# A change to a kernel

A Trainium2 kernel in Tile for eight cores. Each change is traced through the code before it is run; then its result is given, and at the end why.

## The inputs

From the reference program:

~~~python
kernel_name = 'mk_sandwich_d1_jaxref_r8_c86aa6'
~~~

The reference program's inputs, by name, type and shape, before any split over the cores:

~~~text
L0_attn_x: bfloat16 [32, 256, 128]
L0_attn_wqkv: bfloat16 [128, 384]
L0_attn_wo: bfloat16 [128, 128]
L0_ffn_router_w: bfloat16 [4, 128, 4]
L0_ffn_router_b: bfloat16 [4, 4]
L0_ffn_ln_g: bfloat16 [4, 4, 128]
L0_ffn_ln_b: bfloat16 [4, 4, 128]
L0_ffn_w1: bfloat16 [4, 4, 128, 512]
L0_ffn_b1: bfloat16 [4, 4, 512]
L0_ffn_w2: bfloat16 [4, 4, 512, 128]
L0_ffn_b2: bfloat16 [4, 4, 128]
~~~

## The kernel

This version passes the check below. Lines that stand in the diff are not repeated here, as marked.

~~~python
import numpy as np
import ml_dtypes
import concourse.bass as bass
import concourse.tile as tile
from concourse import mybir
F32 = mybir.dt.float32
BF16 = mybir.dt.bfloat16
OP = mybir.AluOpType
AF = mybir.ActivationFunctionType
AX = mybir.AxisListType.X
EPS = 1e-5
# ... lines 12 to 18 stand in the diff
    keep = np.arange(P)[None, :] >= m
    mask = keep.astype(np.float32)
# ... lines 21 to 80 stand in the diff
            if l == 0:
                for t in range(4):
                    nc.sync.dma_start(
# ... lines 84 to 105 stand in the diff
        )
        wq_v = wqkv[:, 0:128].rearrange("p (g j d) -> p g j d", g=4, j=4)
        pq_v = pcw[:, 0:128].rearrange("p (g j d) -> p g j d", g=4, j=4)
        wqz_v = wqz[:].rearrange("p v (g j d) -> p v g j d", g=4, j=4)
        for j in range(4):
            nc.vector.scalar_tensor_tensor(
# ... lines 112 to 122 stand in the diff
            for t in range(n):
                nc.vector.bn_stats(st[:, t, :], src(t))
                nc.vector.bn_aggr(mv[:, t, :], st[:, t, :])
            return mv
        def rstd_of(mv, n, tagp):
            ve = sp.tile([P, n], F32, name="ve", tag="ve" + tagp)
            rstd = sp.tile([P, n], F32, name="rstd", tag="rs" + tagp)
# ... lines 130 to 159 stand in the diff
                        start=True, stop=True,
                    )
                dst = qz[:, :, 2 * jj : 2 * jj + 2, :].rearrange("p t j n -> p j t n")
                if jj == 0:
# ... lines 164 to 174 stand in the diff
                else:
                    nc.tensor.matmul(pv[:, 128:256], xT[:, t, :], wkv[:, 128:256], start=True, stop=True)
                nc.scalar.activation(
# ... lines 178 to 447 stand in the diff
~~~

## The check

Each version is built for the chip and then run in the instruction-level simulator with its race detector on. The run must end, and the outputs must be finite and agree with the reference within bounds. A version can fail by a data race, a semaphore race, a deadlock, NaN or inf, wrong values, a read of memory that it has not written, or a refusal by the build. The simulator fills memory that was never written with NaN and refuses most reads of bytes that still belong to an earlier tile. Tile gives a tile its slot at its first write; tiles of one tag take their slots in the order in which the code first writes them, while other ready work may be reordered; a deadlock over slots is found when the kernel is built. The race detector takes semaphore waits and drains, with what follows from them, as order. Queue order serves between TensorE's matmuls and transposes, except in the row-tile case below; on another engine it does not order a compute instruction's write after an earlier compute instruction's read, whatever the distance. It also counts as data races, when nothing orders them, two engines on one PSUM bank and 32-partition quadrant, reads included; two matmuls from different row tiles of one tiling mode into one bank and quadrant; and two Pool instructions in which different Q7 cores both read or both write the same 16 partitions, the cores being counted from each operand's start partition. A wait on an engine's compute instruction covers its earlier compute instructions. Most reads of SBUF or PSUM bytes last written under another tensor's name are refused, padding included.

## Change 1, to the kernel above

~~~diff
--- before.py
+++ after.py
@@ -12,7 +12,14 @@
 L, E, H, F = 4, 4, 128, 512
 P = 128
 def input_shard_spec():
-    return {"L0_attn_x": (("core_a", "core_b", "hbm"), None, None)}
+    c8 = ("core_a", "core_b", "hbm")
+    return {
+        "L0_attn_x": (c8, None, None),
+        "L0_ffn_w1": (("core_a", "core_b"), "hbm", None, None),
+        "L0_ffn_b1": (("core_a", "core_b"), "hbm", None),
+        "L0_ffn_ln_g": (("core_a", "core_b"), "hbm", None),
+        "L0_ffn_ln_b": (("core_a", "core_b"), "hbm", None),
+    }
 def _consts():
     ident = np.eye(P, dtype=np.float32)
     m = np.arange(P)[:, None]
@@ -21,60 +28,74 @@
     neg = np.where(keep, 0.0, -1e38).astype(np.float32)
     bd = (np.arange(16)[None, :] == (m // 8)).astype(np.float32)
     bd = np.repeat(bd, 9, axis=1)
-    cat = np.concatenate([ident, mask, neg, bd], axis=1)
+    cat = np.concatenate([mask, neg, bd], axis=1)
     thr = np.zeros((P, 16), np.float32)
     for e in range(4):
         for f in range(4):
             thr[:, e * 4 + f] = -1e-37 if f < e else 0.0
-    return cat.astype(ml_dtypes.bfloat16), thr
+    return ident.astype(ml_dtypes.bfloat16), cat.astype(ml_dtypes.bfloat16), thr
 def kernel(tc, ins, outs):
     nc = tc.nc
     x_in = ins["L0_attn_x"]
     out = outs[0]
-    cat_np, thr_np = _consts()
+    id_np, cat_np, thr_np = _consts()
     NC_ = cat_np.shape[1]
     with (
         tc.sbuf_pool(name="const", bufs=1) as cp,
         tc.sbuf_pool(name="work", bufs=2) as wp,
-        tc.sbuf_pool(name="small", bufs=4) as sp,
-        tc.psum_pool(name="ps", bufs=2) as pp,
+        tc.sbuf_pool(name="small", bufs=6) as sp,
+        tc.psum_pool(name="psb", bufs=2) as ppb,
+        tc.psum_pool(name="psm", bufs=4) as ppm,
     ):
+        def big(shape, name):
+            return ppb.tile(shape, F32, name=name, tag="big")
+        def one(shape, name, dt=F32):
+            return ppm.tile(shape, dt, name=name, tag="m")
         xnat = cp.tile([P, 8, H], BF16, name="xnat")
         xv = x_in.rearrange("b (t p) h -> p (b t) h", p=P)
-        xres = [cp.tile([P, 4, H], BF16, name=f"xres{a}") for a in range(2)]
-        xrv = x_in.rearrange("b n h -> (b n) h").rearrange("(a p s) h -> a p s h", a=2, s=4)
+        xres = cp.tile([P, 4, 2, H], BF16, name="xres")
+        ident = cp.tile([P, P], BF16, name="ident")
         cat = cp.tile([P, NC_], BF16, name="cat")
         wqkv = cp.tile([P, 3 * H], BF16, name="wqkv")
         wo = cp.tile([P, H], BF16, name="wo")
         thr = cp.tile([P, 16], F32, name="thr")
         rw = cp.tile([P, L, E], BF16, name="rw")
         rb = cp.tile([P, L * E], BF16, name="rb")
-        gb = cp.tile([32, H], BF16, name="gb")
-        b1s = cp.tile([P, F], BF16, name="b1s")
+        gb = cp.tile([4, H], BF16, name="gb")
+        b1bc = cp.tile([P, 2, F], BF16, name="b1bc")
         b2p = cp.tile([P, L, 4, H], BF16, name="b2p")
-        w1r = [cp.tile([P, E, F], BF16, name=f"w1r{l}") for l in range(L)]
+        w1r = cp.tile([P, 2, F], BF16, name="w1r")
         w2 = [cp.tile([P, E, 4, H], BF16, name=f"w2_{l}") for l in range(L)]
+        nc.scalar.dma_start(ident[:], nc.inline_tensor(id_np, name="id_c")[:, :])
         nc.sync.dma_start(xnat[:, 0:4, :], xv[:, 0:4, :])
         nc.scalar.dma_start(wqkv[:], ins["L0_attn_wqkv"][:, :])
-        nc.scalar.dma_start(cat[:], nc.inline_tensor(cat_np, name="cat_c")[:, :])
+        nc.sync.dma_start(cat[:], nc.inline_tensor(cat_np, name="cat_c")[:, :])
         nc.sync.dma_start(xnat[:, 4:8, :], xv[:, 4:8, :])
-        nc.gpsimd.memset(b1s[:], 0.0)
-        nc.vector.memset(b2p[:], 0.0)
-        nc.gpsimd.dma_start(gb[0:16, :], ins["L0_ffn_ln_g"].rearrange("l e h -> (l e) h"))
-        nc.gpsimd.dma_start(gb[16:32, :], ins["L0_ffn_ln_b"].rearrange("l e h -> (l e) h"))
-        nc.gpsimd.dma_start(b1s[0:16, :], ins["L0_ffn_b1"].rearrange("l e f -> (l e) f"))
-        nc.sync.dma_start(xres[0][:], xrv[0])
-        nc.sync.dma_start(w1r[0][:], ins["L0_ffn_w1"][0].rearrange("e h f -> h e f"))
-        nc.scalar.dma_start(wo[:], ins["L0_attn_wo"][:, :])
-        nc.gpsimd.dma_start(rw[:], ins["L0_ffn_router_w"].rearrange("l h e -> h l e"))
+        nc.sync.dma_start(gb[0:2, :], ins["L0_ffn_ln_g"].rearrange("l e h -> (l e) h"))
+        nc.sync.dma_start(gb[2:4, :], ins["L0_ffn_ln_b"].rearrange("l e h -> (l e) h"))
+        nc.sync.dma_start(w1r[:], ins["L0_ffn_w1"].rearrange("l e h f -> h (l e) f"))
+        nc.gpsimd.dma_start(
+            b1bc[:].rearrange("p a f -> p (a f)"),
+            ins["L0_ffn_b1"].rearrange("l e f -> (l e f)").partition_broadcast(P),
+        )
+        nc.sync.dma_start(wo[:], ins["L0_attn_wo"][:, :])
+        nc.sync.dma_start(xres[:], x_in.rearrange("b (p s) h -> p b s h", s=2))
+        nc.sync.dma_start(thr[:], nc.inline_tensor(thr_np, name="thr_c")[:, :])
+        nc.sync.dma_start(rw[:], ins["L0_ffn_router_w"].rearrange("l h e -> h l e"))
         nc.gpsimd.dma_start(
             rb[:], ins["L0_ffn_router_b"].rearrange("l e -> (l e)").partition_broadcast(P)
         )
-        nc.gpsimd.dma_start(thr[:], nc.inline_tensor(thr_np, name="thr_c")[:, :])
-        nc.sync.dma_start(xres[1][:], xrv[1])
+        ones = cp.tile([P, P], BF16, name="ones")
+        nc.vector.memset(ones[:], 1.0)
+        mhalf = cp.tile([P, 8], F32, name="mhalf")
+        nc.vector.memset(mhalf[:], -0.5)
+        wqz = cp.tile([P, 4, P], BF16, name="wqz")
+        nc.gpsimd.memset(wqz[:], 0.0)
+        nc.gpsimd.memset(b2p[:], 0.0)
+        cmbp = [cp.tile([P, P], BF16, name=f"cmbp{a}") for a in range(3)]
+        for a in range(3):
+            nc.gpsimd.memset(cmbp[a][:], 0.0)
         for l in range(L):
-            if l > 0:
-                nc.sync.dma_start(w1r[l][:], ins["L0_ffn_w1"][l].rearrange("e h f -> h e f"))
             nc.sync.dma_start(
                 w2[l][:], ins["L0_ffn_w2"][l].rearrange("e (p c) h -> p e c h", c=4)
             )
@@ -84,22 +105,11 @@
                         b2p[4 * t : 4 * t + 4, :, t, :],
                         ins["L0_ffn_b2"].rearrange("l e h -> e l h"),
                     )
-        ident = cat[:, 0:128]
-        cmask = cat[:, 128:256]
-        nmask = cat[:, 256:384]
-        bdm = cat[:, 384:528]
-        ones = cp.tile([P, P], BF16, name="ones")
-        nc.gpsimd.memset(ones[:], 1.0)
-        mhalf = cp.tile([P, 8], F32, name="mhalf")
-        nc.gpsimd.memset(mhalf[:], -0.5)
-        wqz = cp.tile([P, 4, P], BF16, name="wqz")
-        nc.gpsimd.memset(wqz[:], 0.0)
-        cmbp = [cp.tile([P, P], BF16, name=f"cmbp{a}") for a in range(2)]
-        for a in range(2):
-            nc.gpsimd.memset(cmbp[a][:], 0.0)
-        nc.gpsimd.tensor_scalar(b1s[0:16, :], b1s[0:16, :], 1.0 / 128.0, 0.0, OP.mult, OP.add)
+        cmask = cat[:, 0:128]
+        nmask = cat[:, 128:256]
+        bdm = cat[:, 256:400]
         wkv = cp.tile([P, 256], BF16, name="wkv")
-        pcw = pp.tile([P, 384], F32, name="pcw", tag="y")
+        pcw = one([P, 384], "pcw")
         nc.tensor.matmul(pcw[:], ones[:], wqkv[:], start=True, stop=True)
         nc.vector.scalar_tensor_tensor(
             wkv[:], pcw[:, 128:384], -1.0 / 128.0, wqkv[:, 128:384], OP.mult, OP.add
@@ -112,11 +122,6 @@
                 wqz_v[:, j, :, j, :], pq_v[:, :, j, :], -1.0 / 128.0, wq_v[:, :, j, :],
                 OP.mult, OP.add,
             )
-        woc = cp.tile([P, H], BF16, name="woc")
-        wos = cp.tile([P, 1], F32, name="wos")
-        nc.vector.tensor_reduce(wos[:], wo[:], AX, OP.add)
-        nc.vector.tensor_scalar(wos[:], wos[:], -1.0 / 128.0, None, OP.mult)
-        nc.vector.tensor_scalar(woc[:], wo[:], wos[:], None, OP.add)
         def bn(src, n, tagp):
             st = sp.tile([P, n, 6], F32, name="st", tag="st" + tagp)
             mv = sp.tile([P, n, 2], F32, name="mv", tag="mv" + tagp)
@@ -130,30 +135,34 @@
             nc.gpsimd.tensor_scalar(ve[:], mv[:, :, 1], 1.0, EPS, OP.mult, OP.add)
             nc.gpsimd.tensor_tensor(rstd[:], ve[:], mhalf[:, 0:n], OP.pow)
             return ve, rstd
-        x1 = [cp.tile([P, 4, H], F32, name=f"x1_{a}") for a in range(2)]
-        X = [cp.tile([P, 4, H], F32, name=f"X{a}") for a in range(2)]
-        first = {}
-        def attn(a):
-            hs = slice(4 * a, 4 * a + 4)
+        x1 = cp.tile([P, 8, H], F32, name="x1")
+        X = cp.tile([P, 8, H], F32, name="X")
+        f_mup = cp.tile([P, 8], F32, name="f_mup")
+        f_r = cp.tile([P, 8], F32, name="f_r")
+        f_std = cp.tile([P, 8], F32, name="f_std")
+        f_nstd = cp.tile([P, 8], F32, name="f_nstd")
+        woc = cp.tile([P, H], BF16, name="woc")
+        def prep_wo():
+            wos = cp.tile([P, 1], F32, name="wos")
+            nc.vector.tensor_reduce(wos[:], wo[:], AX, OP.add)
+            nc.vector.tensor_scalar(wos[:], wos[:], -1.0 / 128.0, None, OP.mult)
+            nc.vector.tensor_scalar(woc[:], wo[:], wos[:], None, OP.add)
+        def prep(a):
             xT = wp.tile([P, 4, P], BF16, name="xT")
-            tp = pp.tile([P, 4, P], BF16, name="tp", tag="misc")
+            tp = one([P, 4, P], "tp", BF16)
             for t in range(4):
-                nc.tensor.transpose(tp[:, t, :], xnat[:, 4 * a + t, :], ident)
+                nc.tensor.transpose(tp[:, t, :], xnat[:, 4 * a + t, :], ident[:])
             nc.scalar.activation(xT[:], tp[:], AF.Copy)
             mv = bn(lambda t: xnat[:, 4 * a + t, :], 4, "a")
             ve, r = rstd_of(mv, 4, "a")
-            r2 = sp.tile([P, 4], F32, name="r2")
-            nc.vector.reciprocal(r2[:], ve[:])
-            se = sp.tile([P, 4], F32, name="se")
-            nc.vector.scalar_tensor_tensor(se[:], ve[:], EPS, r[:], OP.mult, OP.mult)
             xs = xT[:].rearrange("p t n -> p (t n)")
             kT = wp.tile([P, 4, P], BF16, name="kT")
             qz = wp.tile([P, 4, 4, P], BF16, name="qz")
-            pk = pp.tile([P, 4, P], F32, name="pk", tag="misc")
+            pk = one([P, 4, P], "pk")
             nc.tensor.matmul(pk[:].rearrange("p t n -> p (t n)"), wkv[:, 0:128], xs, start=True, stop=True)
             nc.scalar.activation(kT[:], pk[:], AF.Relu)
             for jj in range(2):
-                pq = pp.tile([P, 2, 4, P], F32, name="pq", tag="big")
+                pq = big([P, 2, 4, P], "pq")
                 for j2 in range(2):
                     nc.tensor.matmul(
                         pq[:, j2].rearrange("p t n -> p (t n)"), wqz[:, 2 * jj + j2, :], xs,
@@ -164,11 +173,15 @@
                     nc.scalar.activation(dst, pq[:], AF.Relu)
                 else:
                     nc.vector.tensor_scalar(dst, pq[:], 0.0, None, OP.max)
+            r2 = sp.tile([P, 4], F32, name="r2")
+            nc.vector.reciprocal(r2[:], ve[:])
+            se = sp.tile([P, 4], F32, name="se")
+            nc.vector.scalar_tensor_tensor(se[:], ve[:], EPS, r[:], OP.mult, OP.mult)
             v1 = wp.tile([P, 4, 16, 9], BF16, name="v1")
             ktok = wp.tile([P, 2, P], BF16, name="ktok")
             nc.gpsimd.tensor_copy(v1[:, :, :, 8], r[:].unsqueeze(2).to_broadcast([P, 4, 16]))
             for t in range(4):
-                pv = pp.tile([P, 256], F32, name="pv", tag="y")
+                pv = one([P, 256], "pv")
                 if t % 2 == 0:
                     nc.tensor.matmul(pv[:], xT[:, t, :], wkv[:], start=True, stop=True)
                     nc.scalar.activation(ktok[:, t // 2, :], pv[:, 0:128], AF.Relu)
@@ -178,270 +191,294 @@
                     v1[:, t, :, 0:8], pv[:, 128:256].rearrange("p (h d) -> p h d", d=8),
                     AF.Copy, scale=r2[:, t : t + 1],
                 )
-            kv = wp.tile([P, 2, 144], BF16, name="kv")
-            pkv = pp.tile([P, 2, 144], F32, name="pkv", tag="y")
-            for b in range(2):
-                nc.tensor.matmul(
-                    pkv[:, b, :], ktok[:, b, :], v1[:, 2 * b].rearrange("p h e -> p (h e)"),
-                    start=True, stop=True,
-                )
-            nc.vector.tensor_tensor(kv[:], pkv[:], bdm.unsqueeze(1).to_broadcast([P, 2, 144]), OP.mult)
-            yT_ps = pp.tile([P, 4, P], BF16, name="yTp", tag="misc")
-            yn = wp.tile([P, 4, H], BF16, name="yn")
-            for b in range(2):
-                py = pp.tile([P, 2, 16, 9], F32, name="py", tag="y")
-                for i in range(2):
-                    t = 2 * b + i
-                    sT = wp.tile([P, 4, 4, P], BF16, name="sT")
-                    psd = pp.tile([P, 2, 512], F32, name="psd", tag="big")
-                    psa = pp.tile([P, 2, 512], F32, name="psa", tag="big")
-                    for g in range(2, 4):
+            return kT, qz, v1, ktok, se
+        def batch(a, b, pr):
+            kT, qz, v1, ktok, se = pr
+            kv = wp.tile([P, 144], BF16, name="kv")
+            py = None
+            yn = wp.tile([P, 2, H], BF16, name="yn")
+            for i in range(2):
+                t = 2 * b + i
+                sT = wp.tile([P, 4, 4, P], BF16, name="sT", bufs=3)
+                psa = big([P, 2, 512], "psa")
+                psd = big([P, 2, 512], "psd")
+                for g in range(2, 4):
+                    nc.tensor.matmul(
+                        psa[:, g - 2, :].rearrange("p (j n) -> p j n", n=P), ident[:],
+                        nmask.unsqueeze(1).to_broadcast([P, 4, P]),
+                        start=True, stop=False, skip_group_check=True,
+                    )
+                for g in range(4):
+                    ps = psd if g < 2 else psa
+                    nc.tensor.matmul(
+                        ps[:, g % 2, :], kT[32 * g : 32 * g + 32, t, :],
+                        qz[32 * g : 32 * g + 32, t].rearrange("p j n -> p (j n)"),
+                        start=(g < 2), stop=True, tile_position=(32 * g, 0),
+                        skip_group_check=True,
+                    )
+                nc.vector.tensor_tensor(
+                    sT[:, 0:2].rearrange("p g j n -> p (g j) n"),
+                    psd[:].rearrange("p g (j n) -> p (g j) n", n=P),
+                    cmask.unsqueeze(1).to_broadcast([P, 8, P]),
+                    OP.mult,
+                )
+                nc.scalar.activation(
+                    sT[:, 2:4].rearrange("p g j n -> p g (j n)"), psa[:], AF.Relu
+                )
+                if i == 0:
+                    pkv = one([P, 144], "pkv")
+                    nc.tensor.matmul(
+                        pkv[:], ktok[:, b, :], v1[:, 2 * b].rearrange("p h e -> p (h e)"),
+                        start=True, stop=True,
+                    )
+                    nc.vector.tensor_tensor(kv[:], pkv[:], bdm, OP.mult)
+                    py = one([P, 2, 16, 9], "py")
+                if i == 1:
+                    for j in range(4):
                         nc.tensor.matmul(
-                            psa[:, g - 2, :].rearrange("p (j n) -> p j n", n=P), ident,
-                            nmask.unsqueeze(1).to_broadcast([P, 4, P]),
-                            start=True, stop=False, skip_group_check=True,
+                            py[:, i].rearrange("p h e -> p (h e)"), qz[:, t, j, :], kv[:],
+                            start=(j == 0), stop=False, skip_group_check=True,
                         )
-                    for g in range(4):
-                        ps = psd if g < 2 else psa
-                        nc.tensor.matmul(
-                            ps[:, g % 2, :], kT[32 * g : 32 * g + 32, t, :],
-                            qz[32 * g : 32 * g + 32, t].rearrange("p j n -> p (j n)"),
-                            start=(g < 2), stop=True, tile_position=(32 * g, 0),
-                            skip_group_check=True,
-                        )
-                    nc.vector.tensor_tensor(
-                        sT[:, 0:2].rearrange("p g j n -> p (g j) n"),
-                        psd[:].rearrange("p g (j n) -> p (g j) n", n=P),
-                        cmask.unsqueeze(1).to_broadcast([P, 8, P]),
-                        OP.mult,
-                    )
-                    nc.scalar.activation(
-                        sT[:, 2:4].rearrange("p g j n -> p g (j n)"), psa[:], AF.Relu
-                    )
-                    if i == 1:
-                        for j in range(4):
-                            nc.tensor.matmul(
-                                py[:, i].rearrange("p h e -> p (h e)"), qz[:, t, j, :], kv[:, b, :],
-                                start=(j == 0), stop=False, skip_group_check=True,
-                            )
-                    for hh in range(16):
-                        nc.tensor.matmul(
-                            py[:, i, hh, :], sT[:, hh // 4, hh % 4, :], v1[:, t, hh, :],
-                            start=(i == 0), stop=True, skip_group_check=True,
-                        )
-                den = sp.tile([P, 2, 16], F32, name="den")
-                nc.vector.tensor_tensor(
-                    den[:], py[:, :, :, 8],
-                    se[:, 2 * b : 2 * b + 2].unsqueeze(2).to_broadcast([P, 2, 16]), OP.add,
-                )
-                nc.vector.reciprocal(den[:], den[:])
-                nc.vector.tensor_tensor(
-                    yn[:, 2 * b : 2 * b + 2, :].rearrange("p t (h d) -> p (t h) d", d=8),
-                    py[:].rearrange("p t h e -> p (t h) e")[:, :, 0:8],
-                    den[:].rearrange("p t h -> p (t h)").unsqueeze(2).to_broadcast([P, 32, 8]),
-                    OP.mult,
-                )
-                for i in range(2):
-                    nc.tensor.transpose(yT_ps[:, 2 * b + i, :], yn[:, 2 * b + i, :], ident)
-            yT = wp.tile([P, 512], BF16, name="yT")
-            nc.scalar.activation(yT[:], yT_ps[:].rearrange("p t n -> p (t n)"), AF.Copy)
-            yTs = yT[:].rearrange("p (n s) -> p s n", s=4)
-            po = pp.tile([P, 4, H], F32, name="po", tag="misc")
-            for s in range(4):
+                for hh in range(16):
+                    nc.tensor.matmul(
+                        py[:, i, hh, :], sT[:, hh // 4, hh % 4, :], v1[:, t, hh, :],
+                        start=(i == 0), stop=True, skip_group_check=True,
+                    )
+            den = sp.tile([P, 2, 16], F32, name="den")
+            nc.vector.tensor_tensor(
+                den[:], py[:, :, :, 8],
+                se[:, 2 * b : 2 * b + 2].unsqueeze(2).to_broadcast([P, 2, 16]), OP.add,
+            )
+            nc.vector.reciprocal(den[:], den[:])
+            nc.vector.tensor_tensor(
+                yn[:].rearrange("p t (h d) -> p (t h) d", d=8),
+                py[:].rearrange("p t h e -> p (t h) e")[:, :, 0:8],
+                den[:].rearrange("p t h -> p (t h)").unsqueeze(2).to_broadcast([P, 32, 8]),
+                OP.mult,
+            )
+            tp2 = one([P, 2, P], "yTp", BF16)
+            for i in range(2):
+                nc.tensor.transpose(tp2[:, i, :], yn[:, i, :], ident[:])
+            yT = wp.tile([P, 256], BF16, name="yT")
+            nc.scalar.activation(yT[:], tp2[:].rearrange("p t n -> p (t n)"), AF.Copy)
+            yTs = yT[:].rearrange("p (n s) -> p s n", s=2)
+            po = one([P, 2, H], "po")
+            for s in range(2):
                 nc.tensor.matmul(po[:, s, :], yTs[:, s, :], woc[:], start=True, stop=True)
-            mv = bn(lambda t: po[:, t, :], 4, "o")
-            ve, r = rstd_of(mv, 4, "o")
-            for s in range(4):
+            bb = 2 * a + b
+            sl = slice(2 * bb, 2 * bb + 2)
+            mv = bn(lambda t: po[:, t, :], 2, "o")
+            ve, r = rstd_of(mv, 2, "o")
+            for s in range(2):
                 nc.vector.scalar_tensor_tensor(
-                    x1[a][:, s, :], po[:, s, :], r[:, s : s + 1], xres[a][:, s, :],
+                    x1[:, 2 * bb + s, :], po[:, s, :], r[:, s : s + 1], xres[:, bb, s, :],
                     OP.mult, OP.add,
                 )
-            mv = bn(lambda t: x1[a][:, t, :], 4, "x")
-            ve = sp.tile([P, 2, 4], F32, name="ve2")
-            rr = sp.tile([P, 2, 4], F32, name="rr2")
+            mv = bn(lambda t: x1[:, 2 * bb + t, :], 2, "x")
+            ve = sp.tile([P, 2, 2], F32, name="ve2")
+            rr = sp.tile([P, 2, 2], F32, name="rr2")
             nc.gpsimd.tensor_scalar(ve[:, 0], mv[:, :, 1], 1.0 + EPS, EPS * EPS, OP.mult, OP.add)
             nc.gpsimd.tensor_scalar(ve[:, 1], mv[:, :, 1], 1.0, EPS, OP.mult, OP.add)
             nc.gpsimd.tensor_tensor(
                 rr[:].rearrange("p a b -> p (a b)"), ve[:].rearrange("p a b -> p (a b)"),
-                mhalf[:], OP.pow,
-            )
-            sq = sp.tile([P, 4], F32, name="sq")
+                mhalf[:, 0:4], OP.pow,
+            )
+            nc.gpsimd.tensor_copy(f_r[:, sl], rr[:, 0])
+            sq = sp.tile([P, 2], F32, name="sq")
             nc.gpsimd.tensor_tensor(sq[:], ve[:, 0], rr[:, 0], OP.mult)
-            mup = sp.tile([P, 4], F32, name="mup0")
-            nc.gpsimd.tensor_tensor(mup[:], mv[:, :, 0], sq[:], OP.subtract)
-            std = sp.tile([P, 4], F32, name="std0")
-            nc.gpsimd.tensor_tensor(std[:], sq[:], rr[:, 1], OP.mult)
-            mup0 = sp.tile([P, 4], F32, name="mup00")
-            nc.gpsimd.tensor_scalar(mup0[:], std[:], -1.0, 0.0, OP.mult, OP.add)
-            nmr = sp.tile([P, 4], F32, name="nmr")
+            nc.gpsimd.tensor_tensor(f_mup[:, sl], mv[:, :, 0], sq[:], OP.subtract)
+            nc.gpsimd.tensor_tensor(f_std[:, sl], sq[:], rr[:, 1], OP.mult)
+            nc.gpsimd.tensor_scalar(f_nstd[:, sl], f_std[:, sl], -1.0, 0.0, OP.mult, OP.add)
+            nmr = sp.tile([P, 2], F32, name="nmr")
             nc.gpsimd.tensor_tensor(nmr[:], mv[:, :, 0], rr[:, 1], OP.mult)
             nc.gpsimd.tensor_scalar(nmr[:], nmr[:], -1.0, 0.0, OP.mult, OP.add)
-            for s in range(4):
+            for s in range(2):
                 nc.gpsimd.tensor_scalar(
-                    X[a][:, s, :], x1[a][:, s, :], rr[:, 1, s : s + 1], nmr[:, s : s + 1],
+                    X[:, 2 * bb + s, :], x1[:, 2 * bb + s, :], rr[:, 1, s : s + 1], nmr[:, s : s + 1],
                     OP.mult, OP.add,
                 )
-            first[a] = (x1[a], mup, rr[:, 0], std, mup0)
-        w1f = [cp.tile([P, E, 4, P], BF16, name=f"w1f{l}") for l in range(L)]
-        gT = cp.tile([P, 16], F32, name="gT")
-        bT = cp.tile([P, 16], F32, name="bT")
+        w1m = cp.tile([P, 2, 4, P], BF16, name="w1m")
+        w1a = cp.tile([P, 8, 2, 4, P], BF16, name="w1a")
+        gT = cp.tile([P, 2], F32, name="gT")
+        bT = cp.tile([P, 2], F32, name="bT")
         cs = cp.tile([P, 16], F32, name="cs")
-        def fold_prep():
-            pgb = pp.tile([P, 32], BF16, name="pgb", tag="y")
-            nc.tensor.transpose(pgb[:], gb[:], ident[0:32, 0:32])
-            nc.vector.tensor_copy(gT[:], pgb[:, 0:16])
-            nc.vector.tensor_tensor(bT[:], pgb[:, 16:32], gT[:], OP.subtract)
+        def fold(cc, sem):
+            pgb = one([P, 4], "pgb", BF16)
+            nc.tensor.transpose(pgb[:], gb[:], ident[0:4, 0:4])
+            nc.vector.tensor_copy(gT[:], pgb[:, 0:2])
+            nc.vector.tensor_tensor(bT[:], pgb[:, 2:4], gT[:], OP.subtract)
             nc.vector.tensor_scalar(bT[:], bT[:], 1.0 / 128.0, None, OP.mult)
-            pcs = pp.tile([P, 16], F32, name="pcs", tag="y")
+            for k in range(2):
+                Cm = wp.tile([P, P], BF16, name="Cm")
+                nc.gpsimd.tensor_scalar(
+                    Cm[:], ident[:], gT[:, k : k + 1], bT[:, k : k + 1], OP.mult, OP.add
+                )
+                pf = one([P, F], "pf")
+                nc.tensor.matmul(pf[:], Cm[:], w1r[:, k, :], start=True, stop=True)
+                nc.vector.scalar_tensor_tensor(
+                    w1m[:, k],
+                    b1bc[:, k].rearrange("p (i c) -> p c i", c=4),
+                    1.0 / 128.0,
+                    pf[:].rearrange("p (i c) -> p c i", c=4),
+                    OP.mult, OP.add,
+                )
+            inc = cc.remote_dma_broadcast_einops(
+                w1a[:].rearrange("p r k c i -> p r (k c i)"),
+                w1m[:].rearrange("p k c i -> p (k c i)"), remote_sem=sem,
+                repeat="R p f -> S p R f",
+            )
+            cc.wait_inc(sem, inc, acquire=[w1a[:]])
+        def router_prep():
+            pcs = one([P, 16], "pcs")
             nc.tensor.matmul(pcs[:], ones[:], rw[:].rearrange("p l e -> p (l e)"), start=True, stop=True)
             nc.vector.tensor_copy(cs[:], pcs[:])
-        def fold(l):
-            for e in range(E):
-                le = l * E + e
-                Cm = wp.tile([P, P], BF16, name="Cm")
-                nc.gpsimd.tensor_scalar(
-                    Cm[:], ident, gT[:, le : le + 1], bT[:, le : le + 1], OP.mult, OP.add
-                )
-                pf = pp.tile([P, F], F32, name="pf", tag="misc")
-                nc.tensor.matmul(
-                    pf[:], ident[:, le : le + 1].to_broadcast([P, P]), b1s[:], start=True, stop=False
-                )
-                nc.tensor.matmul(pf[:], Cm[:], w1r[l][:, e, :], start=False, stop=True)
-                nc.any.tensor_copy(w1f[l][:, e], pf[:].rearrange("p (q c) -> p c q", c=4))
-        def step(a, l):
-            xh = X[a]
+        def step(t0, n, l, cmb):
+            src = x1 if l == 0 else X
+            ts = slice(t0, t0 + n)
             if l == 0:
-                src, mup, rstd, std, mup_l = first[a]
+                mup, rstd, std, mup_l = f_mup[:, ts], f_r[:, ts], f_std[:, ts], f_nstd[:, ts]
             else:
-                src = xh
-                mv = bn(lambda t: xh[:, t, :], 4, "m")
-                ve, r = rstd_of(mv, 4, "m")
+                mv = bn(lambda t: X[:, t0 + t, :], n, "m")
+                ve, r = rstd_of(mv, n, "m")
                 rstd = r[:]
-                std = sp.tile([P, 4], F32, name="std")
-                nc.gpsimd.tensor_tensor(std[:], ve[:], rstd, OP.mult)
-                mup = sp.tile([P, 4], F32, name="mup")
-                nc.gpsimd.tensor_tensor(mup[:], mv[:, :, 0], std[:], OP.subtract)
-                mup_l = mup
-            u = wp.tile([P, 4, H], BF16, name="u")
-            tp = pp.tile([P, 4, P], BF16, name="tpu", tag="misc")
-            for t in range(4):
+                std_t = sp.tile([P, n], F32, name="std")
+                nc.gpsimd.tensor_tensor(std_t[:], ve[:], rstd, OP.mult)
+                mup_t = sp.tile([P, n], F32, name="mup")
+                nc.gpsimd.tensor_tensor(mup_t[:], mv[:, :, 0], std_t[:], OP.subtract)
+                std = std_t[:]
+                mup = mup_l = mup_t[:]
+            u = wp.tile([P, n, H], BF16, name="u")
+            tp = one([P, n, P], "tpu", BF16)
+            for t in range(n):
                 nc.vector.tensor_scalar(
-                    u[:, t, :], src[:, t, :], mup[:, t : t + 1], rstd[:, t : t + 1],
+                    u[:, t, :], src[:, t0 + t, :], mup[:, t : t + 1], rstd[:, t : t + 1],
                     OP.subtract, OP.mult,
                 )
-                nc.tensor.transpose(tp[:, t, :], u[:, t, :], ident)
-            uT = wp.tile([P, 4, P], BF16, name="uT")
-            nc.scalar.activation(uT[:], tp[:], AF.Copy)
+                nc.tensor.transpose(tp[:, t, :], u[:, t, :], ident[:])
+            uT = wp.tile([P, n, P], BF16, name="uT")
+            nc.vector.tensor_copy(uT[:], tp[:])
             us = uT[:].rearrange("p t n -> p (t n)")
-            plg = pp.tile([P, 4, E], F32, name="plg", tag="misc")
-            for t in range(4):
+            plg = one([P, n, E], "plg")
+            for t in range(n):
                 nc.tensor.matmul(plg[:, t, :], uT[:, t, :], rw[:, l, :], start=True, stop=True)
-            lb = sp.tile([P, 4, E], F32, name="lb")
+            lb = sp.tile([P, n, E], F32, name="lb")
             nc.gpsimd.tensor_tensor(
-                lb[:], mup_l[:].unsqueeze(2).to_broadcast([P, 4, E]),
-                cs[:, 4 * l : 4 * l + 4].unsqueeze(1).to_broadcast([P, 4, E]), OP.mult,
+                lb[:], mup_l.unsqueeze(2).to_broadcast([P, n, E]),
+                cs[:, 4 * l : 4 * l + 4].unsqueeze(1).to_broadcast([P, n, E]), OP.mult,
             )
             nc.gpsimd.tensor_tensor(
-                lb[:], lb[:], rb[:, 4 * l : 4 * l + 4].unsqueeze(1).to_broadcast([P, 4, E]), OP.add
-            )
-            lg = sp.tile([P, 4, E], F32, name="lg")
-            nc.vector.tensor_tensor(
-                lg[:], plg[:], std[:].unsqueeze(2).to_broadcast([P, 4, E]), OP.mult
+                lb[:], lb[:], rb[:, 4 * l : 4 * l + 4].unsqueeze(1).to_broadcast([P, n, E]), OP.add
+            )
+            lg = sp.tile([P, n, E], F32, name="lg")
+            nc.vector.tensor_tensor(
+                lg[:], plg[:], std.unsqueeze(2).to_broadcast([P, n, E]), OP.mult
             )
             nc.vector.tensor_tensor(lg[:], lg[:], lb[:], OP.add)
-            D = sp.tile([P, 4, E, E], F32, name="D")
-            nc.vector.tensor_tensor(
-                D[:], lg[:].unsqueeze(2).to_broadcast([P, 4, E, E]),
-                lg[:].unsqueeze(3).to_broadcast([P, 4, E, E]), OP.subtract,
+            D = sp.tile([P, n, E, E], F32, name="D")
+            nc.vector.tensor_tensor(
+                D[:], lg[:].unsqueeze(2).to_broadcast([P, n, E, E]),
+                lg[:].unsqueeze(3).to_broadcast([P, n, E, E]), OP.subtract,
             )
             nc.vector.tensor_tensor(
                 D[:], D[:],
-                thr[:].rearrange("p (e f) -> p e f", f=E).unsqueeze(1).to_broadcast([P, 4, E, E]),
+                thr[:].rearrange("p (e f) -> p e f", f=E).unsqueeze(1).to_broadcast([P, n, E, E]),
                 OP.is_gt,
             )
-            rank = sp.tile([P, 4, E], F32, name="rank")
+            rank = sp.tile([P, n, E], F32, name="rank")
             nc.vector.tensor_reduce(rank[:], D[:], AX, OP.add)
-            msk = sp.tile([P, 4, E], F32, name="msk")
+            msk = sp.tile([P, n, E], F32, name="msk")
             nc.vector.tensor_scalar(msk[:], rank[:], 1.5, 0.5, OP.is_lt, OP.mult)
-            ml = sp.tile([P, 4, E], F32, name="ml")
+            ml = sp.tile([P, n, E], F32, name="ml")
             nc.vector.tensor_tensor(ml[:], msk[:], lg[:], OP.mult)
-            sm = sp.tile([P, 4], F32, name="sm")
+            sm = sp.tile([P, n], F32, name="sm")
             nc.vector.tensor_reduce(sm[:], ml[:], AX, OP.add)
             nc.vector.tensor_tensor(
-                ml[:], lg[:], sm[:].unsqueeze(2).to_broadcast([P, 4, E]), OP.subtract
-            )
-            th = sp.tile([P, 4, E], F32, name="th")
+                ml[:], lg[:], sm[:].unsqueeze(2).to_broadcast([P, n, E]), OP.subtract
+            )
+            th = sp.tile([P, n, E], F32, name="th")
             nc.scalar.activation(th[:], ml[:], AF.Tanh)
-            comb = sp.tile([P, 4, E], F32, name="comb")
+            comb = sp.tile([P, n, E], F32, name="comb")
             nc.vector.scalar_tensor_tensor(comb[:], th[:], 1.0, msk[:], OP.add, OP.mult)
-            nc.gpsimd.tensor_copy(cmbp[a][:, 0:16], comb[:].rearrange("p t e -> p (t e)"))
+            nc.gpsimd.tensor_copy(cmb[:, 0 : 4 * n], comb[:].rearrange("p t e -> p (t e)"))
             def bias2():
-                pct = pp.tile([P, P], BF16, name="pct", tag="misc")
-                nc.tensor.transpose(pct[:], cmbp[a][:], ident)
+                pct = one([P, P], "pct", BF16)
+                nc.tensor.transpose(pct[:], cmb[:], ident[:])
                 combT = sp.tile([P, P], BF16, name="combT")
                 nc.scalar.activation(combT[:], pct[:], AF.Copy)
-                pb2 = pp.tile([P, 4, H], F32, name="pb2", tag="misc")
-                for t in range(4):
+                pb2 = one([P, n, H], "pb2")
+                for t in range(n):
                     nc.tensor.matmul(pb2[:, t, :], combT[:], b2p[:, l, t, :], start=True, stop=True)
-                sb2 = wp.tile([P, 4, H], F32, name="sb2")
+                sb2 = wp.tile([P, n, H], F32, name="sb2")
                 nc.scalar.activation(sb2[:], pb2[:], AF.Copy)
-                for t in range(4):
-                    nc.gpsimd.tensor_tensor(xh[:, t, :], xh[:, t, :], sb2[:, t, :], OP.add)
+                for t in range(n):
+                    nc.gpsimd.tensor_tensor(X[:, t0 + t, :], X[:, t0 + t, :], sb2[:, t, :], OP.add)
+            nt = n * P
             for e in range(E):
-                hT = wp.tile([P, 4, 512], BF16, name="hT")
-                for cc in range(2):
-                    ph = pp.tile([P, 2, 512], F32, name="ph", tag="big")
-                    for c2 in range(2):
+                hT = wp.tile([P, 4, nt], BF16, name="hT")
+                cpt = 1024 // nt
+                for c0 in range(0, 4, cpt):
+                    ph = big([P, cpt, nt], "ph")
+                    for c2 in range(cpt):
                         nc.tensor.matmul(
-                            ph[:, c2, :], w1f[l][:, e, 2 * cc + c2, :], us, start=True, stop=True
+                            ph[:, c2, :], w1a[:, 2 * l + e // 2, e % 2, c0 + c2, :], us,
+                            start=True, stop=True,
                         )
-                    nc.scalar.activation(hT[:, 2 * cc : 2 * cc + 2, :], ph[:], AF.Gelu)
-                py = pp.tile([P, 4, H], F32, name="pyy", tag="y")
-                for t in range(4):
+                    nc.scalar.activation(hT[:, c0 : c0 + cpt, :], ph[:], AF.Gelu)
+                py = one([P, n, H], "pyy")
+                for t in range(n):
                     for c in range(4):
                         nc.tensor.matmul(
                             py[:, t, :], hT[:, c, t * P : (t + 1) * P], w2[l][:, e, c, :],
                             start=(c == 0), stop=(c == 3),
                         )
-                for t in range(4):
+                for t in range(n):
                     nc.vector.scalar_tensor_tensor(
-                        xh[:, t, :], py[:, t, :], comb[:, t, e : e + 1], xh[:, t, :],
+                        X[:, t0 + t, :], py[:, t, :], comb[:, t, e : e + 1], X[:, t0 + t, :],
                         OP.mult, OP.add,
                     )
                 if e == 1:
                     bias2()
-        mine = [cp.tile([P, 4, H], BF16, name=f"mine{a}") for a in range(2)]
-        every = [cp.tile([P, 8, 4 * H], BF16, name=f"every{a}") for a in range(2)]
-        def final(a, cc, sem):
-            xh = X[a]
-            mv = bn(lambda t: xh[:, t, :], 4, "f")
-            ve, r = rstd_of(mv, 4, "f")
-            for t in range(4):
+        mine = [cp.tile([P, 2, H], BF16, name=f"mine{b}") for b in range(4)]
+        every = [cp.tile([P, 8, 2 * H], BF16, name=f"every{b}") for b in range(4)]
+        ov = out.rearrange("(r b) (p s) h -> b p r (s h)", r=8, s=2)
+        def final(b, cc, sem):
+            mv = bn(lambda t: X[:, 2 * b + t, :], 2, "f")
+            ve, r = rstd_of(mv, 2, "f")
+            for t in range(2):
                 nc.vector.tensor_scalar(
-                    xh[:, t, :], xh[:, t, :], mv[:, t, 0:1], r[:, t : t + 1],
+                    X[:, 2 * b + t, :], X[:, 2 * b + t, :], mv[:, t, 0:1], r[:, t : t + 1],
                     OP.subtract, OP.mult,
                 )
-                nc.gpsimd.tensor_tensor(mine[a][:, t, :], xh[:, t, :], x1[a][:, t, :], OP.add)
+                nc.gpsimd.tensor_tensor(mine[b][:, t, :], X[:, 2 * b + t, :], x1[:, 2 * b + t, :], OP.add)
             inc = cc.remote_dma_broadcast_einops(
-                every[a][:], mine[a][:].rearrange("p t h -> p (t h)"), remote_sem=sem,
+                every[b][:], mine[b][:].rearrange("p t h -> p (t h)"), remote_sem=sem,
                 repeat="R p f -> S p R f",
             )
-            cc.wait_inc(sem, inc, acquire=[every[a][:]])
-            ov = out.rearrange("b n h -> (b n) h").rearrange("(r a p s) h -> a p r (s h)", r=8, a=2, s=4)
+            cc.wait_inc(sem, inc, acquire=[every[b][:]])
             for q in range(2):
                 eng = nc.sync if q == 0 else nc.scalar
-                eng.dma_start(ov[a][:, 4 * q : 4 * q + 4], every[a][:, 4 * q : 4 * q + 4])
-        fold_prep()
-        attn(0)
-        fold(0)
-        attn(1)
+                eng.dma_start(ov[b][:, 4 * q : 4 * q + 4], every[b][:, 4 * q : 4 * q + 4])
         with tc.collective(
-            replica_groups=[list(range(8))], shared_outs=[every[0][:], every[1][:]], sems=2
+            replica_groups=[list(range(8))],
+            shared_outs=[w1a[:]] + [ev[:] for ev in every], sems=5,
         ) as cc:
+            pr0 = prep(0)
+            fold(cc, cc.sems[4])
+            batch(0, 0, pr0)
+            pr1 = prep(1)
+            prep_wo()
+            batch(0, 1, pr0)
+            batch(1, 0, pr1)
+            batch(1, 1, pr1)
+            router_prep()
             for l in range(L):
-                for a in range(2):
-                    step(a, l)
-                    if a == 0 and l + 1 < L:
-                        fold(l + 1)
-            for a in range(2):
-                final(a, cc, cc.sems[a])
+                step(0, 4, l, cmbp[0])
+                if l == L - 1:
+                    final(0, cc, cc.sems[0])
+                    final(1, cc, cc.sems[1])
+                    step(4, 2, l, cmbp[1])
+                    final(2, cc, cc.sems[2])
+                    step(6, 2, l, cmbp[2])
+                    final(3, cc, cc.sems[3])
+                else:
+                    step(4, 4, l, cmbp[1])
~~~

### Trace

1. Hunks in order.
 - Lines 12-18: `L0_ffn_w1`, `b1`, `ln_g`, `ln_b` become sharded, so each core holds two experts of one layer.
 - Lines 21-80: `ident` gets its own tile and DMA; PSUM pools become `psb` (tag "big", 2 buffers) and `psm` (tag "m", 4 buffers); `b1bc`, `gb`, `w1r` shrink; memsets move up.
 - Lines 84-105: `cat` slices move down by 128 columns; `pcw` takes tag "m".
 - Lines 112-122: the three instructions that write `woc` leave the straight line.
 - Lines 130-159: `x1`, `X`, `f_*`, `woc` are declared, and `prep_wo()` and `prep(a)` defined.
 - Lines 164-174: `r2` and `se` move later in `prep`; `pv` uses tag "m".
 - Lines 178-447: `attn` splits into `prep` and `batch`; `fold` broadcasts folded weights into `w1a`; `step` takes `t0, n`; `final` works per batch; the call order at the end is new.

2. Sharding shapes. Two experts per core give `w1r` [128, 2, 512], matching `rearrange("l e h f -> h (l e) f")` with l=1, e=2. `gb[0:2]` and `gb[2:4]` fill all four rows, so the transpose with `ident[0:4, 0:4]` reads written rows only. `b1bc` takes 1024 elements broadcast to 128 partitions. Rank r holds layer r//2, experts 2(r%2) and 2(r%2)+1; the step reads `w1a[:, 2 * l + e // 2, e % 2, ...]`: for l=0, e=0 slot 0, k 0; for l=1, e=3 slot 3, k 1; for l=3, e=3 slot 7, k 1. The indices agree with a core_a, core_b, hbm rank order.

3. PSUM budget. `big` tiles: `pq` is 2·4·128·4 = 4096 bytes, `psa` and `psd` 2·512·4 = 4096, `ph` 4096 for both n=4 (cpt=2, nt=512) and n=2 (cpt=4, nt=256). Two buffers of two banks make 4 banks. Tag "m": the largest, `pk`, `pf`, `pyy` and `pb2` at n=4, are 2048 bytes, one bank each, times 4 = 4 banks. The total is 8, the number the Trainium skill gives per partition.

4. Bank spans of matmuls. For n=2, `ph[:, c2, :]` is 256 fp32, 1024 bytes, two per bank; each starts and stops at once, so a later clearing of written bits harms nothing. In `batch`, `py` is 2·144·4 = 1152 bytes in one bank. For i=0 every head matmul has start=True and is complete alone. For i=1, j=0 starts, j=1..3 add over the 144 columns, then the 16 heads add with start=False. No start falls between, so the sums stay.

5. Row tiles. `psd[:, 0]` gets g=0 and `psd[:, 1]` g=1; `psa[:, 0]` g=2 and `psa[:, 1]` g=3. Each is 2048 bytes, its own bank, so no two of those row tiles share one. The `nmask` matmul precedes in the same bank, but it uses the full array, not another row tile of one tiling mode.

6. Can tag "m" deadlock? In `batch` at i=0, `pkv` then `py` are first written; `pkv` is released after `kv` is made. `py` stays live until `yn`; then `tp2` and `po` come. Live at once are at most about three, below four. In `step`, `bias2` adds `pct` and `pb2` between `pyy` tiles, each evacuated by ScalarE with no wait on a later tile. Slots free up. "big": `psa` then `psd`, both drained before the next pair. No cycle appears in these lines.

7. `fold`. `w1m[:, k]` has shape p c i = [128, 4, 128], matching `pf` rearranged. `Cm` takes GpSimd with SBUF operands only, which is legal; `pf` is read by VectorE. The GpSimd ops on `f_*`, `sq` and `nmr` also touch SBUF only. `w1a` is covered by `cc.wait_inc(sem, inc, acquire=[w1a[:]])` with its own `cc.sems[4]`, out of `sems=5`; the finals use sems 0 to 3.

8. Router and combination: `step` reads `cs`, written by `router_prep()` before the first `step`. `cmbp[a]` is zeroed whole by `nc.gpsimd.memset(cmbp[a][:], 0.0)`; for n=2 only columns 0:8 are rewritten, the rest stay zero, and `b2p` rows 4t..4t+3 select t=0,1. Nothing unwritten is read here.

9. `woc`: who writes it before its first read? The old code wrote it on the straight line, `nc.vector.tensor_scalar(woc[:], wo[:], wos[:], None, OP.add)`, before `attn(0)`. Now the only printed write is in `prep_wo()`. The read is in `batch`: `nc.tensor.matmul(po[:, s, :], yTs[:, s, :], woc[:], start=True, stop=True)`. The call order is `prep(0)`, `fold`, `batch(0, 0, pr0)`, `prep(1)`, `prep_wo()`, `batch(0, 1, pr0)`.

10. Run by hand. `batch(0, 0)`, i=0 and i=1, forms `py`, `yn`, `tp2`, `yT`, then s=0 issues the matmul with `woc[:]` as moving operand. At this point in code order only the declaration `woc = cp.tile([P, H], BF16, name="woc")` has run. Does the scheduler perhaps put `prep_wo` first? Dependencies follow code order: a write traced after a read is a write-after-read, so it is held behind the read, never before it. Tile also gives a slot only at the first write, so the read even precedes the tile's own slot. Both s=0 and s=1 read 128 columns never written under that name.

11. Is any other write of `woc` possible in omitted lines? All the lines left out of the listing stand in the diff, and in it `woc` is written only inside `prep_wo`. The remaining moved names hold: `ones` and `mhalf` are memset before `pcw` and `rstd_of`, `wqz` before its scalar_tensor_tensor writes, `xres` loaded before `x1`, `se` written inside `prep` before it is returned.

12. Weighing. The read of `woc` in `batch(0, 0)` precedes its only write on every schedule, and nothing else found fails earlier. NaN in the output would be only its consequence if it got further. The forecast is that the version fails first by a read of memory that was never written, at the first `po` matmul or when that read is recorded.

Verdict before the run: it reads memory that it has not written, or goes out of bounds (chance of passing: 3 in 100).

### Result

The version read memory that it had not written, or went out of bounds.

~~~text
concourse.bass_interp.WorkerFailure: Worker process crashed during simulation: 1 (exit code 1), 2 (exit code 1), 3 (exit code 1), 4 (exit code 1), 5 (exit code 1), 6 (exit code 1), 7 (exit code 1), 8 (exit code 1)
Worker 1 raised RuntimeError: Attempt to read data for sbuf tensor woc_175 (id: 36) accessed memory that's uninitialized
(The other workers' errors are in this exception's `raised`, and on stderr.)
~~~

## Trying a fix

Steps 9 and 10 of the trace found this fault: the tensor `woc` that the message names, as `woc_175`, in worker 1, is read by the `po` matmul of `batch(0, 0, pr0)`, while `prep_wo()` is called only afterwards. The repair has to move that call ahead.

~~~diff
--- before.py
+++ after.py
@@ -465,7 +465,7 @@
             pr0 = prep(0)
             fold(cc, cc.sems[4])
+            prep_wo()
             batch(0, 0, pr0)
             pr1 = prep(1)
-            prep_wo()
             batch(0, 1, pr0)
             batch(1, 0, pr1)
~~~

With `prep_wo()` before `batch(0, 0, pr0)`, all 128 columns of `woc` are written from the loaded `wo` before any `po` matmul reads them. The call adds no tile, no PSUM and no semaphore, so the space totals stay. What remains is what the early stop hid: values, the order of the five broadcasts, a race in `step` or `final`. The trace found none there, so passing is likely but not sure. Chance of passing: 82 in 100.

The patched version passed the check.

The pass confirms that `woc` was the fault and that no second one lay behind it in this check; the patched version was not run on a chip. The patch cures the fault, since the same three instructions now run ahead of the first reader. It gives up only their place in code order after `batch(0, 0, pr0)` and `prep(1)`.

## Why change 1 failed

The deciding rule is that a dependence runs from an earlier access in code order to a later one, so a write traced after a read supplies nothing to it. In the passing kernel the three instructions stood on the straight line ahead of `attn(0)`, which protected the read.

A chip would be harmed too: it would multiply by whatever bytes lay in that SBUF, spoiling each core's first batch. That was not run.

The trace in hindsight. The forecast was right. Steps 9 and 10 decided it, by listing the call order against the only write of `woc`, and the result settles them.

Step 1 is false in "the three instructions that write `woc`": one writes `woc`, and the other two write `wos`. It is also false in saying that `b1bc` shrinks: it replaces `b1s`, which was `[P, F]`, and is `[P, 2, F]`, twice as wide; only `gb` and `w1r` shrink. Its "memsets move up" does not hold for `b2p`, whose memset moves down, below the loads.

Step 8 is false in "the rest stay zero" for `cmbp[1]`: the earlier layers call `step(4, 4, l, cmbp[1])`, so at the last layer columns 8:16 still hold values of the layer before. They do no harm, since rows 8 to 15 of `b2p[:, l, t, :]` are zero for t=0 and t=1.

Step 10's remark that "the read even precedes the tile's own slot" was an inference about the builder. The build ended and the simulator met the read, so no refusal over a slot came first.

Step 6 counted live tiles only as "about three". A deadlock over slots is found when the kernel is built, and the failing version reached the simulator, so its build already answers that doubt; the patched version, which keeps those tags and buffer counts, passed as well.

To carry over. When straight-line setup is moved into a helper called later, find each tile the helper alone writes and check that the call comes before the first call whose body reads that tile.
